# A change to a kernel

A Trainium2 kernel in raw Bass. Each change is traced through the code before it is run; then its result is given, and at the end why.

## The kernel

This version passes the check below. Parts that the changes do not touch are left out, as marked.

~~~python
import concourse.bass as bass
from concourse import mybir
from contextlib import ExitStack
F32 = mybir.dt.float32
BF16 = mybir.dt.bfloat16
I32 = mybir.dt.int32
ALU = mybir.AluOpType
ACT = mybir.ActivationFunctionType
# ... lines 9 to 15 stand in the diff
GPI = 2 * HALF
# ... lines 17 to 22 stand in the diff
EPS = 1e-5
SLOPE = 0.01
def ceil(a, b):
    return -(-a // b)
def build_gnn(nc, x, src, dst, W_pre, b_pre, W1, b1, W2, b2, W_post, b_post, weight, attn_l,
              attn_r, out):
    N, D = x.shape
    E = src.shape[0]
    HEADS, DH = attn_l.shape
    KH = D // P
    TILES = ceil(N, P)
    LAST = N - (TILES - 1) * P
    NP = TILES * P
    ITERS = ceil(E, CPI * P)
    CHUNKS = ITERS * CPI
    GROUPS = ITERS * GPI
# ... lines 39 to 41 left out
    RAW = ceil(CHUNKS, P)
    XW = D + HEADS
    BATCHES = TILES // FB
# ... lines 45 to 52 stand in the diff
    drows = nc.dram_tensor("drows", (TILES, P), F32).ap()
    dst_row = dst.rearrange("(a e) -> a e", a=1)
    with ExitStack() as ctx:
        def sb(name, shape, dt=F32):
            return ctx.enter_context(nc.sbuf_tensor(name, shape, dt))
        def sem(name):
            return ctx.enter_context(nc.semaphore(name))
        acc = sb("acc", [P, KH, NP])
# ... lines 61 to 77 stand in the diff
        hbase_i = sb("hbase_i", [1, HALVES], I32)
        stage = sb("stage", [P, 1], I32)
# ... lines 80 to 83 left out
        bc_bc = sb("bc_bc", [P, D])
        bp_bc = sb("bp_bc", [P, D])
        b1c = sb("b1c", [P, KH])
        b2c = sb("b2c", [P, KH])
# ... lines 88 to 95 stand in the diff
        tmp = xin1[:, 0:D].rearrange("p (k n) -> p k n", k=KH)
        z = xin1[:, D:2 * D].rearrange("p (k n) -> p k n", k=KH)
# ... lines 98 to 100 left out
        rs = sb("rs", [P, 2, 4, FB])
        drs = accf[:, 0:3 * TILES].rearrange("p (a t) -> p a t", a=3)
# ... lines 103 to 116 stand in the diff
        sr = sb("sr", [P, 3, FB])
        RW = RAW * P
# ... lines 119 to 123 left out
        CB = CHUNKS + 2 * CPI
        relb = accf[:, 5 * RW:5 * RW + CB // 2].bitcast(BF16)
        iotaw = accf[:, 5 * RW + CB // 2:5 * RW + CB // 2 + DWIN * CPH]
        assert 5 * RW + CB // 2 + DWIN * CPH <= NP
        wtmp = Gf[:, 0:2 * KH * D]
        wpT = wtmp[:, 0:KH * D].rearrange("p (k d) -> p k d", k=KH)
        w1s = wtmp[:, KH * D:].rearrange("p (k d) -> p k d", k=KH)
        misc = Gf[:, 2 * KH * D:]
# ... lines 132 to 134 left out
        prod = misc[:, 4 * D + 8:4 * D + 8 + KH * 2 * D].rearrange("p (k a d) -> p k a d", k=KH, a=2)
        chk = misc[:, 8 * D + 8:8 * D + 8 + 2 * CHUNKS].rearrange("p (a c) -> p a c", a=2)
# ... lines 137 to 143 stand in the diff
        pA = [ctx.enter_context(nc.psum_tensor(f"pA{i}", [P, 512], F32)) for i in range(2)]
        pT = [ctx.enter_context(nc.psum_tensor(f"pT{i}", [P, 512], F32)) for i in range(2)]
        pX = ctx.enter_context(nc.psum_tensor("pX", [P, 512], F32))
        picked = (pA[0], pA[1], pX, pD)
# ... lines 148 to 150 left out
        s_const = sem("s_const")
# ... lines 152 to 165 left out
        d_sel = [sem(f"d_sel{s}") for s in range(RING)]
# ... lines 167 to 184 left out
        p_h = sem("p_h")
        p_hT = sem("p_hT")
# ... lines 187 to 192 stand in the diff
        p_w = [sem("p_w0"), sem("p_w1")]
        p_dve = sem("p_dve")
        g_in = [sem(f"g_in{s}") for s in range(SLOTS)]
        g_sel = [sem(f"g_sel{s}") for s in range(RING)]
        g_agg = sem("g_agg")
        g_add = sem("g_add")
        c_dbc = sem("c_dbc")
# ... lines 200 to 205 stand in the diff
        c1_w = sem("c1_w")
        c2_x = sem("c2_x")
# ... lines 208 to 220 left out
        w_T = sem("w_T")
# ... lines 222 to 243 left out
        LEFT = FULL + (REST > 0) - (ITERS - 2) * CPI
        def gathered(c, u, s):
            last = (ITERS // 2 - 1) * CPG + min(max(LEFT - s * CPG, 0), CPG)
            if isinstance(u, int) and u == ITERS // 2 - 1:
                return 16 * (c + 1) * last
            return u * (16 * CPG) + (c * last + CPG) * 16
        def cols(t):
            return bass.ds(t * P, P)
# ... lines 252 to 263 left out
        def _(sp):
# ... lines 265 to 279 left out
            sp.dma_start(bp_bc[:, :], b_post.rearrange("(a d) -> a d", a=1).to_broadcast([P, D])).then_inc(s_wload, 16)
            for a, w in enumerate((attn_r, attn_l)):
                sp.dma_start(attn[:, a, :], w.rearrange("(a h) d -> a (h d)", a=1).to_broadcast([P, D])).then_inc(s_wload, 16)
            with nc.allow_non_contiguous_dma(reason="three bias columns of 256 values"):
                for o, i in ((b1c[:, :], b1), (b2c[:, :], b2), (bpre_c, b_pre)):
                    sp.dma_start(o, i.rearrange("(k p) -> p k", p=P)).then_inc(s_bload, 16)
            def load_batch(n, b, tiles):
                sp.dma_start(xin[:, b, 0:tiles, :],
                             x[bass.ds(n * (FB * P), tiles * P), :].rearrange("(t p) d -> p t d", p=P))\
                  .then_inc(p_x[b], 16)
            def store_batch(n, b):
                sp.dma_start(tab1[bass.ds(n * (FB * P), FB * P), :].rearrange("(t p) d -> p t d", p=P),
                             tab[:, b, :, :]).then_inc(p_w[b], 16)
# ... lines 293 to 295 left out
            sp.dma_start(dscr.rearrange("t p -> (t p)").unsqueeze(0), deg[0:1, :]).then_inc(s_dout, 16)
            sp.wait_ge(s_dout, 16)
            sp.dma_start(degr, dscr).then_inc(s_din, 16)
            def sequence(i, loads):
                for b in range(2):
# ... lines 301 to 303 left out
                    sp.wait_ge(p_tab, i * (2 * FB) + FB * (b + 1))
# ... lines 305 to 314 left out
            def load_dinv(t):
                sp.dma_start(dbc[:, :], drows[bass.ds(t, 1), :].to_broadcast([P, P])).then_inc(c_dbc, 16)
            load_dinv(0)
            with sp.Fori(0, TILES - 1) as t:
# ... lines 319 to 329 stand in the diff
                sp.dma_start(xtab[cols(t), :], xo[:, 0:XW]).then_inc(c2_w, 16)
                sp.dma_start(ltab[cols(t), :], xo[:, XW:XW + HEADS]).then_inc(c2_w, 16)
            with sp.Fori(0, TILES - 2) as t:
# ... lines 333 to 335 left out
                sp.dma_start(xin[:, 0, 0, :], x[cols(t + 1), :]).then_inc(c2_x, 16)
# ... lines 337 to 344 left out
            def store_out(b, q, tiles):
                sp.dma_start(out[bass.ds(b * FB * P, tiles * P), :].rearrange("(t p) d -> p t d", p=P),
# ... lines 347 to 350 left out
            def load_windows(b, q):
                _, at = nc.values_load_multi_w_load_instructions(
                    tbase_i[0:1, bass.ds(b * FB, FB)], engines=[mybir.EngineType.SP], min_val=0,
                    max_val=TOP,
                    skip_runtime_bounds_check_because="bases are node numbers, held where windows fit")
                for f in range(FB):
                    sp.dma_start(win[:, q, f, :], xtab[bass.ds(at[f], WIN), :]).then_inc(f_win[q], 16)
# ... lines 358 to 385 left out
        def _(pool):
            pool.memset(ones[:, :], 1.0)
            pool.memset(ones_b[:, :], 1.0)
            pool.memset(ident[:, :], 0.0).then_inc(s_const, 1)
            pool.iota(iota[:, :], [[1, P]], base=0, channel_multiplier=0,
                      allow_small_or_imprecise_dtypes=True).then_inc(s_const, 1)
            pool.wait_ge(s_const, 2)
            pool.affine_select(out=ident[:, :], in_=ident[:, :], compare_op=ALU.not_equal, fill=1.0,
                               base=0, pattern=[[-1, P]], channel_multiplier=1).then_inc(s_const, 1)
            pool.iota(gchk[:, 1, :].rearrange("p (i g) -> p i g", g=GPI), [[P, ITERS], [0, GPI]],
                      base=(1 - LAG) * P, channel_multiplier=0,
                      allow_small_or_imprecise_dtypes=True).then_inc(s_gate, 1)
            pool.iota(iotaw, [[1, DWIN], [0, CPH]], base=0, channel_multiplier=0,
                      allow_small_or_imprecise_dtypes=True).then_inc(s_iota, 1)
            pool.memset(deg, 1.0).then_inc(s_ones, 1)
            def gather(to, table, index):
                return pool.indirect_dma_start(out=to, out_offset=None, in_=table,
                                               in_offset=bass.IndirectOffsetOnAxis(ap=index, axis=0))
# ... lines 404 to 411 left out
                            gather(lg[:, q, t, :], ltab, fst[:, q, 1, t:t + 1]).then_inc(f_in[q], 16)
            pool.wait_ge(s_flag, 1)
            bad = pool.value_load(flag_i[0:1, 0:1], min_val=0, max_val=1)
            for q in range(2):
                pool.wait_ge(p_w[q], 16 * (BATCHES // 2))
            with pool.If(bad == 0):
                for c, table in enumerate((tab1, tab2)):
                    if c:
                        pool.wait_ge(c1_w, 16 * TILES + 16)
                    for k in range(GROUPS):
                        s = k % SLOTS
                        if k >= SLOTS:
                            pool.wait_ge(g_agg, c * GROUPS + k - SLOTS + 1)
                        for j in range(CPG):
                            n = k * CPG + j
                            if n < FULL + (REST > 0):
                                gather(G[:, s * CPG + j, :], table, idx[:, n:n + 1]).then_inc(g_in[s], 16)
                attention_rows(True)
            with pool.Else():
                for c, table in enumerate((tab1, tab2)):
                    if c:
                        pool.wait_ge(c1_w, 16 * TILES + 16)
                    with pool.Fori(0, FULL + (REST > 0)) as k:
                        hold(pool, "pool", w_idx, k + (c * (FULL + (REST > 0)) + 1))
                        gather(G[:, 0, :], table, stage[:, 0:1]).then_inc(w_in, 16)
                attention_rows(False)
        @block.scalar
        def _(act):
            def relu_ln(o, i, b, m):
                return act.activation(o, i, ACT.Relu, bias=nrm[:, b, 1, m:m + 1], scale=nrm[:, b, 0, m:m + 1])
# ... lines 442 to 444 left out
            root(0, FB, p_var, p_sd, 1)
            act.wait_ge(s_degc, 1)
# ... lines 447 to 453 stand in the diff
                        if m % FB == 0:
                            act.wait_ge(p_ln, i * 2 + m // FB + 1)
                        relu_ln(h[:, m % 2, :], xin[:, m // FB, m % FB, :], m // FB, m % FB).then_inc(p_h, 1)
                    if 1 <= m <= 2 * FB:
# ... lines 458 to 470 stand in the diff
            with act.Fori(1, BATCHES // 2 - 1) as i:
# ... lines 472 to 476 left out
            act.sem_inc(c1_w, 16)
# ... lines 478 to 486 left out
            def tile_rest(c, t):
                T = t + c * TILES
# ... lines 489 to 496 stand in the diff
                else:
                    root(0, 1, c2_var, c2_sd, t + 1)
                    act.wait_ge(c2_ln, t + 1)
                    relu_ln(h[:, 0, :].rearrange("p (k n) -> p k n", k=KH), acc[:, :, cols(t)], 0, 0)\
                        .then_inc(c2_h, 1)
                    act.wait_ge(c2_hT, t + 1)
                    act.copy(hT[:, 0, :, :].rearrange("p k n -> p (k n)"), pT[0][:, 0:D]).then_inc(c2_hTc, 1)
                    act.wait_ge(c2_w, t * 32 + 32)
                    act.wait_ge(c2_px, t + 1)
                    act.copy(xo[:, :], pX[:, 0:D + 2 * HEADS]).then_inc(c2_xo, 1)
            def put_f(b, q):
                act.copy(fst[:, q, 0, :], fdst[:, bass.ds(b * FB, FB)])
                act.copy(fst[:, q, 1, :], idx[:, bass.ds(b * FB, FB)]).then_inc(f_idx[q], 1)
# ... lines 510 to 512 left out
            def selT_copies(b, q):
                for part in range(2):
                    n = (CPG, FB - CPG)[part] * P
                    act.wait_ge(f_T, b * 2 + part + 1)
                    act.copy(selT[q][part][:, 0:n], agg[part][0:WIN, 0:n]).then_inc(f_Tc, 1)
            def rows(j, q, first, last):
                b = 2 * j + q
                if not (last and q):
                    selT_copies(b + 1, 1 - q)
                if not first:
                    act.wait_ge(f_ob, b - 1)
                for f in range(FB):
                    act.wait_ge(f_rows, b * FB + f + 1)
                    act.copy(xg[:, q, f, :], picked[f % 4][:, 0:XW]).then_inc(f_x, 1)
                    if f == 2 and not (first and q == 0):
                        exps(b - 1)
                        if not (last and q):
# ... lines 530 to 554 left out
            with act.If(bad == 0):
                for c in range(2):
                    with act.Fori(0, TILES - LAG) as t:
# ... lines 558 to 565 left out
            with act.Else():
                for c in range(2):
                    C = FULL + (REST > 0)
                    act.copy(stage[:, 0:1], idx[:, 0:1]).then_inc(w_idx, 1)
                    with act.Fori(1, C) as k:
                        act.wait_ge(w_done, k + c * C)
                        act.copy(stage[:, 0:1], idx[:, bass.ds(k, 1)]).then_inc(w_idx, 1)
# ... lines 573 to 577 left out
        def _(pe):
            def transposes(to, of, last):
# ... lines 580 to 585 stand in the diff
                    ins = pe.matmul(to[:, 0:n], lhsT(k), w[:, k, :], start=(k == 0), stop=(k == KH - 1))
                ins.then_inc(last, 1)
            pe.wait_ge(s_const, 3)
            pe.wait_ge(s_rawf, 2)
            n = 0
            for f in (rawf_s, rawf_d):
                for k in range(0, RAW, 4):
# ... lines 593 to 595 left out
                    for m in range(w):
                        ins = pe.transpose(agg[n % 2][:, m * P:(m + 1) * P],
                                           f[:, (k + m) * P:(k + m + 1) * P], ident[:, :])
                    ins.then_inc(s_rawT, 1)
                    n += 1
            pe.wait_ge(s_rawc, n)
            pe.matmul(pX[:, 0:GROUPS], ones[0:1, :], dstT[0:1, 0:CHUNKS:CPG], start=True, stop=True)\
# ... lines 603 to 606 left out
            for k in range(KH):
                for m in range(KH):
                    ins = pe.transpose(pT[k][:, m * P:(m + 1) * P], wpre[:, m, k * P:(k + 1) * P], ident[:, :])
            ins.then_inc(s_wT, 1)
            pe.wait_ge(s_wTc, 1)
            pe.wait_ge(s_bload, 48)
            for m in range(KH):
                for k in range(KH):
                    ins = pe.matmul(pA[m][:, 0:D], wpT[:, k, m * P:(m + 1) * P], w1s[:, k, :],
                                    start=(k == 0), stop=(k == KH - 1))
            for k in range(KH):
                ins = pe.matmul(pD[:, 0:D], bpre_c[:, k:k + 1].to_broadcast([P, P]), w1s[:, k, :],
                                start=(k == 0), stop=(k == KH - 1))
            ins.then_inc(s_wc, 1)
            pe.wait_ge(s_flag, 1)
            bad = pe.value_load(flag_i[0:1, 0:1], min_val=0, max_val=1)
            with pe.If(bad == 0):
                with pe.Fori(0, HALVES // DEG) as u:
                    for n in range(DEG):
                        q = n % RING
                        pe.wait_ge(d_sel[q], u * (DEG // RING) + (n // RING + 1))
                        pe.wait_ge(d_add, u * DEG + (n + 1))
                        for j in range(CPH):
                            ins = pe.matmul(agg[q % 2][0:1, 0:DWIN], ones_b[:, 0:1], selb[:, q, :, j],
                                            start=(j == 0), stop=(j == CPH - 1))
                        ins.then_inc(d_agg, 1)
            pe.wait_ge(s_din, 16)
            pe.transpose(pX[:, 0:TILES], degr, ident[0:TILES, 0:TILES]).then_inc(s_degT, 1)
            pe.wait_ge(s_dinv, 1)
# ... lines 636 to 642 stand in the diff
                    if 1 <= m <= 2 * FB:
# ... lines 644 to 653 stand in the diff
            pe.wait_ge(p_acc, TILES)
            def project(c, t):
                pe.wait_ge(c_z, t + (c * TILES + 2))
                dense(pA[0], lambda k: z[:, k, :], (Wp if c else W2s)[:, :, :], c_a)
# ... lines 658 to 664 stand in the diff
            def attention(c, t):
                if c:
                    pe.wait_ge(c2_hTc, t + 1)
                    dense(pX, lambda k: hT[:, 0, k, :], Wx[:, :, :], c2_px)
            def consume(c, t):
                for step in (project, turn, attention):
                    step(c, t)
            def group(c, i, r, g, u):
                s = 2 * r + g // HALF
                if g % HALF == 0:
                    pe.wait_ge(g_sel[s], u + staged(c, s))
                pe.wait_ge(g_in[r * GPI + g], gathered(c, u, r * GPI + g))
# ... lines 677 to 686 stand in the diff
                for part in range(2):
# ... lines 688 to 695 stand in the diff
                if not (last and q):
                    transpose_sel(b + 1, j + q, 1 - q)
                pe.wait_ge(f_Tc, b * 2 + 2)
                pe.wait_ge(f_win[q], j * (16 * FB) + 16 * FB)
                for f in range(FB):
                    before = f - 2 if f < 3 else f - 3
                    pe.wait_ge(f_x, b * FB + (before + 4))
                    pe.matmul(picked[f % 4][:, 0:XW], selT[q][f // CPG][:, (f % CPG) * P:(f % CPG + 1) * P],
# ... lines 704 to 710 stand in the diff
                                order[g](c, i - LAG)
                            if g < GPI:
                                group(c, i, r, g, u)
                    iterations(pe, iteration, True)
                    for step, t in ((project, 2), (turn, 2), (project, 1), (attention, 2), (turn, 1), (attention, 1)):
                        step(c, TILES - t)
# ... lines 717 to 724 left out
            with pe.Else():
                for c in range(2):
# ... lines 727 to 733 stand in the diff
        def _(dve):
            class Chain:
                def __init__(self, sem, at=0):
                    self.sem, self.at = sem, at
                def __call__(self, ins, more=0, apart=False):
                    self.at += 1
                    ins.then_inc(self.sem, 1)
# ... lines 741 to 743 left out
                        dve.wait_ge(self.sem, self.at + more)
            link = Chain(s_dve)
# ... lines 746 to 751 stand in the diff
            n = 0
            for which in range(2):
                for k in range(0, RAW, 4):
                    w = min(min(4, RAW - k) * P, CHUNKS - k * P)
                    dve.wait_ge(s_rawT, n + 1)
                    to = dstT if which else idx
                    dve.tensor_copy(to[:, k * P:k * P + w], agg[n % 2][:, 0:w]).then_inc(s_rawc, 1)
# ... lines 759 to 762 left out
            link(dve.tensor_scalar(base_bc[:, :], pX[:, 0:GROUPS], float(TOP), None, ALU.min))
            link(dve.tensor_copy(base_i[0:1, :], base_bc[0:1, :]))
            relv = rel[:, 0:CHUNKS].rearrange("p (g j) -> p g j", j=CPG)
            link(dve.tensor_tensor(relv, dstT[:, 0:CHUNKS].rearrange("p (g j) -> p g j", j=CPG),
                                   base_bc[:, :].unsqueeze(2).to_broadcast([P, GROUPS, CPG]), ALU.subtract))
            relv = relb[:, 0:CHUNKS].rearrange("p (g j) -> p g j", j=CPH)
            link(dve.tensor_tensor(relv, dstT[:, 0:CHUNKS].rearrange("p (g j) -> p g j", j=CPH),
                                   base_bc[:, 0:GROUPS:HALF].unsqueeze(2).to_broadcast([P, HALVES, CPH]),
                                   ALU.subtract))
            link(dve.tensor_copy(hbase_i[0:1, :], base_bc[0:1, 0:GROUPS:HALF]))
            link(dve.tensor_copy(tbase_i[0:1, :].rearrange("p (g j) -> p g j", j=CPG),
                                 base_bc[0:1, 0:ceil(TILES, CPG)].unsqueeze(2).to_broadcast([1, ceil(TILES, CPG), CPG])))
            for a, (r, last) in enumerate(((rel, WIN - 1), (relb, DWIN - 1))):
                link(dve.scalar_tensor_tensor(out=chk[:, a, :], in0=r[:, 0:CHUNKS], scalar=float(last),
                                              in1=r[:, 0:CHUNKS], op0=ALU.subtract, op1=ALU.mult))
            link(dve.tensor_tensor(chk[:, 0, :], chk[:, 0, :], chk[:, 1, :], ALU.max))
            if CHUNKS > FULL + (REST > 0):
                link(dve.memset(chk[:, 0, FULL + (REST > 0):], 0.0))
            if REST:
                assert REST % 32 == 0
# ... lines 783 to 787 left out
            link(dve.tensor_reduce(fsum[:, 1:2], gchk[:, 0, 0:ceil(E, CPG * P)], axis=AX.X, op=ALU.add))
            dve.tensor_tensor(fsum[:, 4:5], fsum[:, 0:1], fsum[:, 1:2], ALU.add).then_inc(s_viol, 1)
            dve.wait_ge(s_vsum, 1)
            dve.tensor_scalar(flag_i[0:1, 0:1], pX[0:1, 0:1], 0.0, None, ALU.is_gt).then_inc(s_flag, 1)
            for r in (rel, relb):
# ... lines 793 to 798 left out
            for k in range(KH):
                ins = dve.tensor_copy(wpT[:, k, :], pT[k][:, 0:D])
            ins.then_inc(s_wTc, 1)
            dve.wait_ge(s_flag, 1)
            bad = dve.value_load(flag_i[0:1, 0:1], min_val=0, max_val=1)
            def polish(to, r, v, t, step):
                step(dve.tensor_tensor(t, r, r, ALU.mult))
                step(dve.tensor_tensor(t, t, v, ALU.mult))
                step(dve.tensor_scalar(t, t, -0.5, 1.5, ALU.mult, ALU.add))
                step(dve.tensor_tensor(to, r, t, ALU.mult))
            def variance(b, n, var):
                dve.tensor_scalar(rs[:, b, 0, 0:n], mv[:, b, 0:n, 1], EPS, None, ALU.add).then_inc(var, 1)
            def rstd(b, n, sd, at, link, last):
# ... lines 812 to 814 left out
                dve.scalar_tensor_tensor(out=nrm[:, b, 1, 0:n], in0=mv[:, b, 0:n, 0], scalar=-1.0,
                                         in1=nrm[:, b, 0, 0:n], op0=ALU.mult, op1=ALU.mult).then_inc(last, 1)
            def moments(b, tiles, of, chain, more):
                for m in tiles:
                    for k in range(KH):
                        ins = dve.bn_stats(stats[:, m, k, :], of(m, k))
                chain(ins, more, apart=True)
                for m in tiles:
                    ins = dve.bn_aggr(mv[:, b, m, :], stats[:, m, :, :])
                return ins
            def of_batch(b):
                return lambda m, k: xin[:, b, m, k * P:(k + 1) * P]
            PAIRS = [range(m, min(m + 2, FB)) for m in range(0, FB, 2)]
            dve.wait_ge(p_x[0], 16)
            chain = Chain(p_dve)
            for pair in PAIRS:
                ins = moments(0, pair, of_batch(0), chain, 0)
            chain(ins)
            variance(0, FB, p_var)
            rstd(0, FB, p_sd, 1, chain, p_ln)
            assert chain.at == 10
            dve.wait_ge(s_wc, 1)
            for m in range(KH):
                dve.tensor_copy(Wc[:, m, :], pA[m][:, 0:D])
            dve.tensor_copy(bc_bc[:, :], pD[:, 0:D])
            for k in range(KH):
                for a in range(2):
                    ins = dve.tensor_tensor(prod[:, k, a, :], Wx[:, k, 0:D], attn[:, a, :], ALU.mult)
            link(ins)
            for k in range(KH):
                for a in range(2):
                    o = D + a * HEADS
                    ins = dve.tensor_reduce(Wx[:, k, o:o + HEADS],
                                            prod[:, k, a, :].rearrange("p (h d) -> p h d", h=HEADS),
                                            axis=AX.X, op=ALU.add)
            ins.then_inc(s_wcc, 1)
# ... lines 851 to 860 stand in the diff
                    max_val=TOP,
                    skip_runtime_bounds_check_because="bases are node numbers, held where windows fit")
                return values
            with dve.If(bad == 0):
                def select_b(k, q):
                    dve.tensor_tensor(selb[:, q, :, :],
                                      relb[:, bass.ds(k * CPH, CPH)].unsqueeze(1).to_broadcast([P, DWIN, CPH]),
                                      iotab[:, :, :], ALU.is_equal).then_inc(d_sel[q], 1)
                for q in range(RING):
                    select_b(q, q)
                dve.sem_inc(d_add, 2)
                with dve.Fori(0, HALVES // DEG) as u:
                    for n in range(DEG):
                        q = n % RING
                        if q == 0:
                            at = windows(u * DEG + n, RING, hbase_i)
                        dve.wait_ge(d_agg, u * DEG + (n + 1))
                        dve.wait_ge(d_add, u * DEG + (n + 2))
                        dve.tensor_tensor(acc[0:1, 1, bass.ds(at[q], DWIN)], acc[0:1, 1, bass.ds(at[q], DWIN)],
                                          agg[q % 2][0:1, 0:DWIN], ALU.add).then_inc(d_add, 1)
                        select_b(u * DEG + (n + RING), q)
                dve.wait_ge(d_add, HALVES + 2)
            with dve.Else():
                with dve.Fori(0, E) as e:
                    n = dve.value_load(dst_row[0:1, bass.ds(e, 1)], min_val=0, max_val=N - 1)
                    dve.tensor_scalar(acc[0:1, 1, bass.ds(n, 1)], acc[0:1, 1, bass.ds(n, 1)], 1.0, None, ALU.add)\
# ... lines 887 to 892 left out
            link(dve.reciprocal(drs[:, 1, :], drs[:, 1, :]))
            polish(dinv[:, :], drs[:, 1, :], drs[:, 0, :], drs[:, 2, :], link)
# ... lines 895 to 911 stand in the diff
                    for b, at in ((1, 0), (0, 9)):
                        if b == 0 and last:
                            continue
                        if m == at:
                            dve.wait_ge(p_x[b], 16 * i + (16 if b else 32) + (16 if b and last else 0))
                        if at <= m < at + len(PAIRS):
                            ins = moments(b, PAIRS[m - at], of_batch(b), chain, more)
                            if m == at + len(PAIRS) - 1:
                                chain(ins, more)
# ... lines 921 to 923 left out
                assert chain.at == (10 if last else 20)
# ... lines 925 to 928 left out
            def scaled(c, t):
                T = t + c * TILES
                dve.wait_ge(c_dbc, T * 16 + 16)
# ... lines 932 to 940 stand in the diff
                    chain(dve.tensor_tensor(tsb[:, 0, :], xin[:, 0, 0, :], bp_bc[:, :], ALU.add), more)
                    dve.wait_ge(c_a, T + 1)
                    chain(dve.tensor_tensor(acc[:, :, cols(t)],
                                            pA[0][:, 0:D].rearrange("p (k n) -> p k n", k=KH),
                                            tsb[:, 0, :].rearrange("p (k n) -> p k n", k=KH), ALU.add), more)
                    dve.sem_inc(c2_x1, 1)
                    chain(moments(0, range(1), lambda m, k: acc[:, k, cols(t)], chain, more), more)
                    variance(0, 1, c2_var)
# ... lines 949 to 957 stand in the diff
                more = j * 16
                for q in range(2):
# ... lines 960 to 965 left out
                    chain(dve.tensor_tensor(sm[:, 0, :, :], xg[:, q, :, D:XW], lg[:, q, :, :], ALU.add), more)
                    chain(dve.scalar_tensor_tensor(out=sm[:, 1, :, :], in0=sm[:, 0, :, :], scalar=SLOPE,
                                                   in1=sm[:, 0, :, :], op0=ALU.mult, op1=ALU.max), more)
                    chain(dve.tensor_reduce(sr[:, 0, :], sm[:, 1, :, :], axis=AX.X, op=ALU.max), more)
                    dve.tensor_tensor(sm[:, 2, :, :], sm[:, 1, :, :],
                                      sr[:, 0, :].unsqueeze(2).to_broadcast([P, FB, HEADS]), ALU.subtract)\
                       .then_inc(f_sh, 1)
                    if fast and not last:
# ... lines 974 to 976 left out
                    chain(dve.tensor_reduce(sr[:, 1, :], sm[:, 3, :, :], axis=AX.X, op=ALU.add), more)
                    chain(dve.reciprocal(sr[:, 2, :], sr[:, 1, :]), more)
                    chain(dve.tensor_tensor(sm[:, 4, :, :], sm[:, 3, :, :],
                                            sr[:, 2, :].unsqueeze(2).to_broadcast([P, FB, HEADS]), ALU.mult), more)
                    chain(dve.tensor_tensor(wt.rearrange("p f (h d) -> p f h d", h=HEADS),
                                            xg[:, q, :, 0:D].rearrange("p f (h d) -> p f h d", h=HEADS),
                                            sm[:, 4, :, :].unsqueeze(3).to_broadcast([P, FB, HEADS, DH]), ALU.mult), more)
                    chain(dve.tensor_reduce(att[:, :, :], wt[:, :, :].rearrange("p f (h d) -> p f d h", h=HEADS),
                                            axis=AX.X, op=ALU.add), more)
                    if not first:
                        dve.wait_ge(f_out[q], 16 * j)
                    for k in range(KH):
                        ins = dve.tensor_tensor(
                            ob[:, q, :, k * P:(k + 1) * P].rearrange("p f (r d) -> p f r d", d=DH),
                            acc[:, k, bass.ds(b * (FB * P), FB * P)].rearrange("p (f r d) -> p f r d", f=FB, d=DH),
                            att[:, :, :].unsqueeze(2).to_broadcast([P, FB, P // DH, DH]), ALU.add)
                    ins.then_inc(f_ob, 1)
                assert chain.at == 16
            with dve.If(bad == 0):
                dve.sem_inc(g_add, 2)
                for c in range(2):
                    if c:
                        dve.wait_ge(c1_acc, TILES)
                    for q in range(2):
                        select(sel, 0, q, q, g_sel[q])
                    def iteration(i, r, consuming, u=0):
                        if consuming:
                            dve.wait_ge(g_add, i * GPI + (c * GROUPS + 2))
                            scaled(c, i - LAG)
                        at = windows(i * GPI, GPI)
                        for g in range(GPI):
                            if g % HALF == 0:
# ... lines 1009 to 1014 stand in the diff
                            dve.wait_ge(g_add, n + 2)
                            dve.tensor_tensor(acc[:, :, bass.ds(at[g], WIN)], acc[:, :, bass.ds(at[g], WIN)],
                                              agg[g % 2][:, 0:KH * WIN].rearrange("p (k n) -> p k n", k=KH),
# ... lines 1018 to 1026 stand in the diff
                select_f(2, 0)
                attend(0, True, True)
# ... lines 1029 to 1031 left out
            with dve.Else():
                C = FULL + (REST > 0)
                for c in range(2):
                    if c:
                        dve.wait_ge(c1_acc, TILES)
                    def edges(k, n):
                        dve.wait_ge(w_T, k + (c * C + 1))
                        dve.tensor_copy(tmp[:, :, :], pT[0][:, 0:D].rearrange("p (k n) -> p k n", k=KH))\
                           .then_inc(w_c, 1)
                        hold(dve, "dve", w_c, k + (c * C + 1))
                        with dve.Fori(0, n) as j:
                            d = dve.value_load(dst_row[0:1, bass.ds(k * P + j, 1)], min_val=0, max_val=N - 1)
                            dve.tensor_tensor(acc[:, :, bass.ds(d, 1)], acc[:, :, bass.ds(d, 1)],
                                              tmp[:, :, bass.ds(j, 1)], ALU.add).then_inc(w_add, 1)
# ... lines 1046 to 1048 left out
                        edges(k, P)
                    if REST:
# ... lines 1051 to 1056 stand in the diff
                    attend(j, False, False)
_INS = ["x", "src", "dst", "L0_gnn_W_pre", "L0_gnn_b_pre", "L0_gnn_W1", "L0_gnn_b1", "L0_gnn_W2",
        "L0_gnn_b2", "L0_gnn_W_post", "L0_gnn_b_post", "L1_gnn_weight", "L1_gnn_attn_l",
        "L1_gnn_attn_r"]
def kernel(**inputs):
# ... lines 1062 to 1067 left out
    for name in _INS:
        a = _np.ascontiguousarray(inputs[name])
        arrays[f"in_{name}_dram"] = a
        args.append(nc.dram_tensor(f"in_{name}_dram", a.shape, _mybir.dt.from_np(a.dtype), kind="ExternalInput").ap())
    args.append(nc.dram_tensor("out_0_dram", inputs["x"].shape, F32, kind="ExternalOutput").ap())
# ... lines 1073 to 1075 left out
~~~

## The check

Each version is built for the chip and then run in the instruction-level simulator with its race detector on. The run must end, and the outputs must be finite and agree with the reference within bounds. A version can fail by a data race, a semaphore race, a deadlock, NaN or inf, wrong values, a read of memory that it has not written, or a refusal by the build. The simulator fills memory that was never written with NaN and refuses most reads of bytes that still belong to an earlier tile.

## Change 1, to the kernel above

~~~diff
--- before.py
+++ after.py
@@ -9,7 +9,7 @@
 AX = mybir.AxisListType
 P = 128
 CPG = 4
-WIN = 80
+WIN = 48
 DWIN = 80
 DEG = 28
 HALF = 2
@@ -17,6 +17,7 @@
 CPH = CPG * HALF
 CPI = 2 * CPH
 RING = 4
+PIECES = 3
 SLOTS = 2 * GPI
 LAG = 2
 FB = 7
@@ -45,8 +46,9 @@
     TOP = NP - max(WIN, DWIN)
     assert TILES % (2 * FB) == 0 and ITERS == TILES and KH == 2 and HEADS * DH == D
     assert HALVES % DEG == 0 and DEG % RING == 0 and RAW * P >= CHUNKS and GROUPS <= 512 and ITERS % 2 == 0 and LAG == 2
-    tab1 = nc.dram_tensor("tab1", (NP, D), F32).ap()
-    tab2 = nc.dram_tensor("tab2", (NP, D), F32).ap()
+    PW = PIECES * D
+    tab1 = nc.dram_tensor("tab1", (NP, PW), BF16).ap()
+    tab2 = nc.dram_tensor("tab2", (NP, PW), BF16).ap()
     xtab = nc.dram_tensor("xtab", (NP, XW), F32).ap()
     ltab = nc.dram_tensor("ltab", (NP, HEADS), F32).ap()
     dscr = nc.dram_tensor("dscr", (TILES, P), F32).ap()
@@ -61,17 +63,22 @@
         accf = acc[:, :, :].rearrange("p h n -> p (h n)")
         idx = sb("idx", [P, CHUNKS + CPI], I32)
         fdst = sb("fdst", [P, TILES], I32)
-        rel = sb("rel", [P, CHUNKS + CPI])
+        rel = sb("rel", [P, CHUNKS + CPI], BF16)
         base_i = sb("base_i", [1, GROUPS], I32)
         base_bc = sb("base_bc", [P, GROUPS])
         iota = sb("iota", [P, P])
         ident = sb("ident", [P, P])
+        ident_b = sb("ident_b", [P, P], BF16)
         ones = sb("ones", [P, P])
         ones_b = sb("ones_b", [P, P], BF16)
         dinv = sb("dinv", [P, TILES])
-        G = sb("G", [P, RING * CPH, D])
-        sel = sb("sel", [P, RING * CPH, WIN])
-        selb = sel[:, :, :].rearrange("p j w -> p (j w)")[:, 0:RING * CPH * DWIN // 2].bitcast(BF16)\
+        G = sb("G", [P, RING * CPH, PW], BF16)
+        GF = RING * CPH * PW // 2
+        Gf = G[:, :, :].rearrange("p j d -> p (j d)").bitcast(F32)
+        sel = sb("sel", [P, RING, WIN, CPH], BF16)
+        self_ = sel[:, :, :, :].rearrange("p s w j -> p (s w j)")[:, 0:2 * FB * WIN]\
+            .rearrange("p (f w) -> p f w", w=WIN)
+        selb = Gf[:, GF - RING * CPH * DWIN // 2:GF].bitcast(BF16)\
             .rearrange("p (s w j) -> p s w j", s=RING, j=CPH)
         iotab = sb("iotab", [P, DWIN, CPH], BF16)
         tbase_i = sb("tbase_i", [1, ceil(TILES, CPG) * CPG], I32)
@@ -88,8 +95,9 @@
         xin = sb("xin", [P, 2, FB, D])
         h = sb("h", [P, 2, D])
         hT = sb("hT", [P, 2, KH, P])
-        tsb = sb("tsb", [P, 2, D])
-        tab = sb("tab", [P, 2, FB, D])
+        tsb = sb("tsb", [P, 4, D])
+        tab = Gf[:, 0:2 * FB * PW // 2].bitcast(BF16).rearrange("p (b f d) -> p b f d", b=2, f=FB)
+        tabs = sb("tabs", [P, PW], BF16)
         drow = sb("drow", [P, P])
         dbc = sb("dbc", [P, P])
         xin1 = xin[:, 1, :, :].rearrange("p t d -> p (t d)")
@@ -103,14 +111,13 @@
         degr = accf[0:TILES, 4 * TILES:4 * TILES + P]
         nrm = sb("nrm", [P, 2, 2, FB])
         flag_i = sb("flag_i", [1, 1], I32)
-        Gf = G[:, :, :].rearrange("p j d -> p (j d)")
         xg = Gf[:, 0:2 * FB * XW].rearrange("p (q f w) -> p q f w", q=2, f=FB)
         win = Gf[0:WIN, 2 * FB * XW:4 * FB * XW].rearrange("p (q f w) -> p q f w", q=2, f=FB)
-        assert 2 * WIN >= DWIN and 4 * FB * XW <= RING * CPH * D and CPG <= FB <= 2 * CPG and 2 * FB <= RING * CPH
+        wt = Gf[:, 4 * FB * XW:4 * FB * XW + FB * D].rearrange("p (f d) -> p f d", f=FB)
+        att = Gf[:, 4 * FB * XW + FB * D:4 * FB * XW + FB * (D + DH)].rearrange("p (f d) -> p f d", f=FB)
+        assert 4 * FB * XW + FB * (D + DH) <= GF and CPG <= FB <= 2 * CPG and 2 * FB <= RING * CPH
         ob = xin
         selT = [[a[0:WIN, :, :].rearrange("p k d -> p (k d)") for a in pair] for pair in ((W2s, Wp), (Wc, Wx))]
-        wt = tab[:, 0, :, :]
-        att = tab[:, 1, :, 0:DH]
         lg = sb("lg", [P, 2, FB, HEADS])
         fst = sb("fst", [P, 2, 2, FB], I32)
         sm = sb("sm", [P, 6, FB, HEADS])
@@ -137,7 +144,7 @@
         gchk = misc[:, 8 * D + 8 + 2 * CHUNKS:8 * D + 8 + 2 * CHUNKS + 2 * GROUPS]\
             .rearrange("p (a c) -> p a c", a=2)
         fsum = misc[:, 8 * D + 8 + 2 * CHUNKS + 2 * GROUPS:8 * D + 16 + 2 * CHUNKS + 2 * GROUPS]
-        assert 2 * KH * D + 8 * D + 16 + 2 * CHUNKS + 2 * GROUPS <= RING * CPH * D
+        assert 2 * KH * D + 8 * D + 16 + 2 * CHUNKS + 2 * GROUPS <= GF - RING * CPH * DWIN // 2
         deg = acc[0:1, 1, :]
         agg = [ctx.enter_context(nc.psum_tensor(f"agg{i}", [P, 512], F32)) for i in range(2)]
         pD = ctx.enter_context(nc.psum_tensor("pD", [P, 512], F32))
@@ -187,6 +194,9 @@
         p_hTc = sem("p_hTc")
         p_a = sem("p_a")
         p_t = sem("p_t")
+        p_hi = sem("p_hi")
+        p_rest = sem("p_rest")
+        p_mid = sem("p_mid")
         p_tab = sem("p_tab")
         p_tT = sem("p_tT")
         p_acc = sem("p_acc")
@@ -200,6 +210,9 @@
         c_tmp = sem("c_tmp")
         c_z = sem("c_z")
         c_a = sem("c_a")
+        c1_hi = sem("c1_hi")
+        c1_rest = sem("c1_rest")
+        c1_mid = sem("c1_mid")
         c1_tab = sem("c1_tab")
         c1_tT = sem("c1_tT")
         c1_acc = sem("c1_acc")
@@ -319,11 +332,11 @@
                 sp.wait_ge(c_tmp, t + 1)
                 load_dinv(t + 1)
                 sp.wait_ge(c1_tab, t + 1)
-                sp.dma_start(tab2[cols(t), :], tab[:, 0, 0, :]).then_inc(c1_w, 16)
+                sp.dma_start(tab2[cols(t), :], tabs[:, :]).then_inc(c1_w, 16)
             sp.wait_ge(c_tmp, TILES)
             load_dinv(0)
             sp.wait_ge(c1_tab, TILES)
-            sp.dma_start(tab2[cols(TILES - 1), :], tab[:, 0, 0, :]).then_inc(c1_w, 16)
+            sp.dma_start(tab2[cols(TILES - 1), :], tabs[:, :]).then_inc(c1_w, 16)
             sp.dma_start(xin[:, 0, 0, :], x[0:P, :]).then_inc(c2_x, 16)
             def store_x(t):
                 sp.wait_ge(c2_xo, t + 1)
@@ -447,7 +460,7 @@
             act.activation(drs[:, 1, :], drs[:, 0, :], ACT.Sqrt).then_inc(s_droot, 1)
             def sequence(i, first, last):
                 done = i * (2 * FB)
-                for m in range(2 * FB + 2):
+                for m in range(2 * FB + 3):
                     if m == 5:
                         root(1, FB, p_var, p_sd, i * 2 + 2)
                     if m < 2 * FB:
@@ -458,13 +471,17 @@
                         act.wait_ge(p_hT, done + m)
                         act.copy(hT[:, (m - 1) % 2, :, :].rearrange("p k n -> p (k n)"),
                                  pT[(m - 1) % 2][:, 0:D]).then_inc(p_hTc, 1)
-                    if m >= 2:
+                    if 2 <= m <= 2 * FB + 1:
                         n = m - 2
                         if n % FB == 0 and not first:
                             act.wait_ge(p_w[n // FB], 16 * i)
                         act.wait_ge(p_t, done + n + 1)
-                        act.activation(tab[:, n // FB, n % FB, :], tsb[:, n % 2, :], ACT.Copy,
-                                       scale=dinv[:, bass.ds(i * (2 * FB) + n, 1)]).then_inc(p_tab, 1)
+                        act.activation(tab[:, n // FB, n % FB, 0:D], tsb[:, n % 4, :], ACT.Copy,
+                                       scale=dinv[:, bass.ds(i * (2 * FB) + n, 1)]).then_inc(p_hi, 1)
+                    if m >= 3:
+                        n = m - 3
+                        act.wait_ge(p_rest, done + n + 1)
+                        act.copy(tab[:, n // FB, n % FB, D:2 * D], tsb[:, n % 4, :]).then_inc(p_mid, 1)
                     if m == 2 * FB - 1 and not last:
                         root(0, FB, p_var, p_sd, i * 2 + 3)
             sequence(0, True, False)
@@ -489,8 +506,10 @@
                 if c == 0:
                     act.wait_ge(c1_w, t * 16 + 16)
                     act.wait_ge(c_a, T + 1)
-                    act.activation(tab[:, 0, 0, :], pA[0][:, 0:D], ACT.Copy,
-                                   scale=dinv[:, bass.ds(t, 1)]).then_inc(c1_tab, 1)
+                    act.activation(tabs[:, 0:D], pA[0][:, 0:D], ACT.Copy,
+                                   scale=dinv[:, bass.ds(t, 1)]).then_inc(c1_hi, 1)
+                    act.wait_ge(c1_rest, t + 1)
+                    act.copy(tabs[:, D:2 * D], tsb[:, 0, :]).then_inc(c1_mid, 1)
                     act.wait_ge(c1_tT, t + 1)
                     act.copy(acc[:, :, cols(t)], pT[0][:, 0:D].rearrange("p (k n) -> p k n", k=KH))\
                        .then_inc(c1_acc, 1)
@@ -580,6 +599,12 @@
                 for k in range(KH):
                     ins = pe.transpose(to[:, k * P:(k + 1) * P], of(k), ident[:, :])
                 ins.then_inc(last, 1)
+            def unsplit(to, of, last):
+                for k in range(KH):
+                    for p in range(PIECES):
+                        ins = pe.matmul(to[:, k * P:(k + 1) * P], of(p * D + k * P), ident_b[:, :],
+                                        start=(p == 0), stop=(p == PIECES - 1))
+                ins.then_inc(last, 1)
             def dense(to, lhsT, w, last):
                 n = w.shape[-1]
                 for k in range(KH):
@@ -636,7 +661,7 @@
             pe.transpose(pX[0:TILES, 0:P], dinv[:, :], ident[:, :]).then_inc(s_dinvT, 1)
             def sequence(i):
                 done = i * (2 * FB)
-                for m in range(2 * FB + 2):
+                for m in range(2 * FB + 4):
                     if m < 2 * FB:
                         pe.wait_ge(p_h, done + m + 1)
                         transposes(pT[m % 2], lambda k: h[:, m % 2, k * P:(k + 1) * P], p_hT)
@@ -644,10 +669,10 @@
                         q = (m - 1) % 2
                         pe.wait_ge(p_hTc, done + m)
                         dense(pA[q], lambda k: hT[:, q, k, :], Wc[:, :, :], p_a)
-                    if m >= 2:
-                        n = m - 2
+                    if m >= 4:
+                        n = m - 4
                         pe.wait_ge(p_tab, done + n + 1)
-                        transposes(agg[n % 2], lambda k: tab[:, n // FB, n % FB, k * P:(k + 1) * P], p_tT)
+                        unsplit(agg[n % 2], lambda o: tab[:, n // FB, n % FB, o:o + P], p_tT)
             pe.wait_ge(s_wcc, 1)
             with pe.Fori(0, BATCHES // 2) as i:
                 sequence(i)
@@ -658,7 +683,7 @@
             def turn(c, t):
                 if c == 0:
                     pe.wait_ge(c1_tab, t + 1)
-                    transposes(pT[0], lambda k: tab[:, 0, 0, k * P:(k + 1) * P], c1_tT)
+                    unsplit(pT[0], lambda o: tabs[:, o:o + P], c1_tT)
                 else:
                     pe.wait_ge(c2_h, t + 1)
                     transposes(pT[0], lambda k: h[:, 0, k * P:(k + 1) * P], c2_hT)
@@ -677,10 +702,12 @@
                 pe.wait_ge(g_add, i * GPI + (c * GROUPS + g + 1))
                 first = 2 * r * CPH + g * CPG
                 for k in range(KH):
-                    for j in range(first, first + CPG):
-                        ins = pe.matmul(agg[g % 2][:, k * WIN:(k + 1) * WIN],
-                                        G[:, j, k * P:(k + 1) * P], sel[:, j, :],
-                                        start=(j == first), stop=(j == first + CPG - 1))
+                    for j in range(CPG):
+                        for p in range(PIECES):
+                            o = p * D + k * P
+                            ins = pe.matmul(agg[g % 2][:, k * WIN:(k + 1) * WIN], G[:, first + j, o:o + P],
+                                            sel[:, s, :, g % HALF * CPG + j],
+                                            start=(j + p == 0), stop=(j == CPG - 1 and p == PIECES - 1))
                 ins.then_inc(g_agg, 1)
             def transpose_sel(b, k, q, first=False):
                 hold(pe, "pe", f_sel[q], k + 1)
@@ -688,8 +715,8 @@
                     if not first:
                         hold(pe, "pe", f_Tc, b * 2 - 1 + part)
                     for f in range(part * CPG, (CPG, FB)[part]):
-                        ins = pe.transpose(agg[part][0:WIN, (f - part * CPG) * P:(f - part * CPG + 1) * P],
-                                           sel[:, q * FB + f, :], ident[:, :])
+                        ins = pe.matmul(agg[part][0:WIN, (f - part * CPG) * P:(f - part * CPG + 1) * P],
+                                        self_[:, q * FB + f, :], ident_b[:, :], start=True, stop=True)
                     ins.then_inc(f_T, 1)
             def pick(j, q, last):
                 b = 2 * j + q
@@ -704,7 +731,7 @@
                               win[:, q, f, :], start=True, stop=True).then_inc(f_rows, 1)
             with pe.If(bad == 0):
                 for c in range(2):
-                    order = ({1: project, 2: turn}, {1: project, 3: turn, 4: attention})[c]
+                    order = ({1: project, 3: turn}, {1: project, 3: turn, 4: attention})[c]
                     def iteration(i, r, consuming, u=0):
                         for g in range(GPI + 1):
                             if consuming and g in order:
@@ -727,7 +754,7 @@
                     C = FULL + (REST > 0)
                     with pe.Fori(0, C) as k:
                         pe.wait_ge(w_in, k * 16 + (c * C + 1) * 16)
-                        transposes(pT[0], lambda m: G[:, 0, m * P:(m + 1) * P], w_T)
+                        unsplit(pT[0], lambda o: G[:, 0, o:o + P], w_T)
                     with pe.Fori(0, TILES) as t:
                         consume(c, t)
         @block.vector
@@ -746,6 +773,8 @@
             dve.memset(raw_s, 0)
             dve.memset(raw_d, 0).then_inc(s_pad, 1)
             dve.memset(idx[:, CHUNKS:], 0)
+            dve.wait_ge(s_const, 3)
+            dve.tensor_copy(ident_b[:, :], ident[:, :])
             dve.wait_ge(s_edges, 32 * (1 + (FULL % P > 0) + (REST > 0)))
             dve.tensor_copy(rawf_s, raw_s).then_inc(s_rawf, 1)
             dve.tensor_copy(rawf_d, raw_d).then_inc(s_rawf, 1)
@@ -851,10 +880,9 @@
             dve.wait_ge(s_wcc, 1)
             dve.wait_ge(s_ones, 1)
             def select(to, i, s, q, last):
-                dve.tensor_tensor(to[:, s * CPH:(s + 1) * CPH, :],
-                                  rel[:, bass.ds(i * CPI + q * CPH, CPH)].unsqueeze(2).to_broadcast([P, CPH, WIN]),
-                                  iota[:, 0:WIN].unsqueeze(1).to_broadcast([P, CPH, WIN]),
-                                  ALU.is_equal).then_inc(last, 1)
+                dve.tensor_tensor(to[:, s, :, :],
+                                  rel[:, bass.ds(i * CPI + q * CPH, CPH)].unsqueeze(1).to_broadcast([P, WIN, CPH]),
+                                  iotab[:, 0:WIN, :], ALU.is_equal).then_inc(last, 1)
             def windows(g, n, bases=base_i):
                 _, values = nc.values_load_multi_w_load_instructions(
                     bases[0:1, bass.ds(g, n)], engines=[mybir.EngineType.DVE], min_val=0,
@@ -895,17 +923,29 @@
             dve.sem_inc(s_dinv, 1)
             dve.wait_ge(s_dinvT, 1)
             dve.tensor_copy(drow[0:TILES, :], pX[0:TILES, 0:P]).then_inc(s_drow, 1)
+            def rest(to, of, t, hi, last):
+                dve.scalar_tensor_tensor(out=to, in0=of, scalar=dinv[:, bass.ds(t, 1)], in1=hi,
+                                         op0=ALU.mult, op1=ALU.subtract).then_inc(last, 1)
             def sequence(i, last):
                 done = i * (2 * FB)
                 chain = Chain(p_dve)
                 more = i * 20 + 10
-                for m in range(2 * FB + 2):
+                for m in range(2 * FB + 4):
                     if 1 <= m <= 2 * FB:
                         q = (m - 1) % 2
                         dve.wait_ge(p_a, done + m)
-                        dve.tensor_tensor(tsb[:, q, :], pA[q][:, 0:D], bc_bc[:, :], ALU.add).then_inc(p_t, 1)
-                    if m >= 2:
+                        dve.tensor_tensor(tsb[:, (m - 1) % 4, :], pA[q][:, 0:D], bc_bc[:, :], ALU.add).then_inc(p_t, 1)
+                    if 2 <= m <= 2 * FB + 1:
                         n = m - 2
+                        dve.wait_ge(p_hi, done + n + 1)
+                        rest(tsb[:, n % 4, :], tsb[:, n % 4, :], done + n, tab[:, n // FB, n % FB, 0:D], p_rest)
+                    if 3 <= m <= 2 * FB + 2:
+                        n = m - 3
+                        dve.wait_ge(p_mid, done + n + 1)
+                        dve.tensor_tensor(tab[:, n // FB, n % FB, 2 * D:PW], tsb[:, n % 4, :],
+                                          tab[:, n // FB, n % FB, D:2 * D], ALU.subtract).then_inc(p_tab, 1)
+                    if m >= 4:
+                        n = m - 4
                         dve.wait_ge(p_tT, done + n + 1)
                         dve.tensor_copy(acc[:, :, cols(done + n)],
                                         agg[n % 2][:, 0:D].rearrange("p (k n) -> p k n", k=KH)).then_inc(p_acc, 1)
@@ -932,9 +972,17 @@
                 dve.wait_ge(c_z, T + 1)
                 dve.tensor_tensor(tmp[:, :, :], acc[:, :, cols(t)],
                                   dbc[:, :].unsqueeze(1).to_broadcast([P, KH, P]), ALU.mult).then_inc(c_tmp, 1)
+            def split(c, t):
+                if c == 0:
+                    dve.wait_ge(c1_hi, t + 1)
+                    rest(tsb[:, 0, :], pA[0][:, 0:D], t, tabs[:, 0:D], c1_rest)
             def residual(c, t):
                 T = t + c * TILES
-                if c:
+                if c == 0:
+                    dve.wait_ge(c1_mid, t + 1)
+                    dve.tensor_tensor(tabs[:, 2 * D:PW], tsb[:, 0, :], tabs[:, D:2 * D], ALU.subtract)\
+                       .then_inc(c1_tab, 1)
+                else:
                     chain = Chain(c2_dve)
                     more = t * 9
                     dve.wait_ge(c2_x, 16 * t + 16)
@@ -949,9 +997,9 @@
                     rstd(0, 1, c2_sd, t + 1, lambda x: chain(x, more), c2_ln)
                     assert chain.at == 9
             def select_f(b, q):
-                dve.tensor_tensor(sel[:, q * FB:(q + 1) * FB, :],
+                dve.tensor_tensor(self_[:, q * FB:(q + 1) * FB, :],
                                   rel[:, bass.ds(b * FB, FB)].unsqueeze(2).to_broadcast([P, FB, WIN]),
-                                  iota[:, 0:WIN].unsqueeze(1).to_broadcast([P, FB, WIN]),
+                                  iotab[:, 0:WIN, 0].unsqueeze(1).to_broadcast([P, FB, WIN]),
                                   ALU.is_equal).then_inc(f_sel[q], 1)
             def attend(j, first, fast, last=False):
                 chain = Chain(f_dve)
@@ -1009,6 +1057,8 @@
                                 s = 2 * (1 - r) + g // HALF
                                 select(sel, i + 1, s, g // HALF, g_sel[s])
                             if consuming and g == 1:
+                                split(c, i - LAG)
+                            if consuming and g == 2 - c:
                                 residual(c, i - LAG)
                             n = i * GPI + (c * GROUPS + g)
                             dve.wait_ge(g_agg, n + 1)
@@ -1018,9 +1068,11 @@
                                               ALU.add).then_inc(g_add, 1)
                     iterations(dve, iteration)
                     dve.wait_ge(g_add, (c + 1) * GROUPS + 2)
-                    for step in (scaled, residual):
-                        for t in (TILES - 2, TILES - 1):
-                            step(c, t)
+                    for t in (TILES - 2, TILES - 1):
+                        scaled(c, t)
+                    for t in (TILES - 2, TILES - 1):
+                        split(c, t)
+                        residual(c, t)
                 for q in range(2):
                     select_f(q, q)
                 dve.wait_ge(f_T, 2)
@@ -1051,6 +1103,7 @@
                         edges(FULL, REST)
                     with dve.Fori(0, TILES) as t:
                         scaled(c, t)
+                        split(c, t)
                         residual(c, t)
                 attend(0, True, False)
                 with dve.Fori(1, BATCHES // 2) as j:
~~~

### Trace

1. Hunks in diff order.
- `WIN` becomes 48; `PIECES = 3`; `PW = 768` with D = 256 (KH = 2, P = 128).
- `tab1`, `tab2` become BF16 rows of PW.
- `rel` becomes BF16; new `ident_b`; `G` becomes BF16 [P, 32, 768]; `Gf` is its F32 view, GF = 12288 words; `sel` becomes BF16 [P, 4, 48, 8] with view `self_`; `selb` moves to the tail of `Gf`.
- `tsb` gets 4 slots; `tab` moves from its own buffer into `Gf[:, 0:5376]`; new `tabs`.
- `wt`, `att` move into `Gf`; asserts change.
- New semaphores `p_hi`, `p_rest`, `p_mid`, `c1_hi`, `c1_rest`, `c1_mid`.
- SP stores `tabs` to `tab2`.
- ACT writes high and middle pieces, in the prologue and in `tile_rest`.
- PE gains `unsplit`, a lag of 4, bf16 `group` and `transpose_sel`; `turn` moves to g = 3.
- DVE builds `ident_b`, has a new `select`, `rest`, `split`, `residual`, and a new tail order.

2. Space. `G` grows 32768 to 49152 B, `sel` falls 10240 to 3072, `tab` drops 14336, `tsb` adds 2048, `tabs` 1536, `ident_b` 256, and `rel` halves. The net is negative, so space is no issue.

3. Window size and bf16 `rel`. Valid values are 0 to 47, exact in bf16, and the check `(r-47)*r` keeps its sign after rounding. `TOP` still uses max(48, 80), so a clipped last base could give `rel` above 47. Would that corrupt anything? It raises `flag_i` and takes the Else branch, which is a complete path. N is not printed, so which branch runs is open.

4. Operands. `unsplit` multiplies `of(p * D + k * P)` by `ident_b`, both bf16, into fp32 PSUM. `start=(p == 0)` opens k = 0 and closes it before k = 1 starts in the same bank; clearing bits leaves data, as the Trainium skill's PSUM page states. `group` starts at j+p = 0 and stops at j = 3, p = 2; its `sel[:, s, :, g % HALF * CPG + j]` matches what `select` writes. `transpose_sel` yields [48, 128] from a [P, 48] stationary operand. `rest` has one PSUM input at most. All legal. `ident_b` is written after `s_const` 3, long before PE's first use behind `s_wcc`.

5. Prologue ring. Tile n: DVE writes `tsb[n%4]` at m = n+1, ACT writes high at n+2, DVE `rest` at n+2, ACT middle at n+3, DVE low at n+3 (`p_tab`), PE `unsplit` at n+4, DVE copy at n+4. First trip n = 0: `p_t` 1, `p_hi` 1, `p_rest` 1, `p_mid` 1, `p_tab` 1, `p_tT` 1, each waited by the next actor. Slot reuse by n+4 comes at m = n+5, after the reads. Last trip n = 13: ACT reaches m = 16 and PE, DVE reach m = 17; the ranges cover it. `agg[n%2]`: PE writes n after `p_tab` n, which DVE issues after copying n-2 at m = n+2. `pA`: `p_hTc` m follows ACT's `p_t` wait for n = m-3, hence the DVE read. No cycle and no bank conflict here.

6. First-phase tile loop. DVE: `split` at g = 1, `residual` at g = 2. PE: `project` at g = 1, `turn` at g = 3. ACT: `c1_hi`, wait `c1_rest`, `c1_mid`, wait `c1_tT`. Does DVE block PE? Group 0 precedes `project`, which releases `c_a`, then `c1_hi`, then `split`. PE group 2 needs only add 0, and `turn` needs `c1_tab`, issued before add 2, which needs group 2, already issued. It moves. `tabs` for t+1 is written by ACT after `c1_tT` for t; `pA[0]` is rewritten only after `turn`, which waits `c1_tab`. The tail runs scaled, scaled, split, residual, split, residual against PE's project, turn, project, turn, which matches.

7. Moved `selb`. Words 11008 to 12288; the assert keeps `misc` below 11008, and `tab` ends at 5376. DVE's trailing `select_b` writes are followed on DVE's FIFO by work that leads to `p_w`, so gathers come later. Closed.

8. Moved `tab` against its old occupants. `wtmp` and `misc` lie under it. ACT's first write waits `p_t`, behind `p_a`, behind PE's `pe.wait_ge(s_wcc, 1)`, which follows the last reads of `w1s` and `prod`. Closed.

9. Moved `tab` against its next occupant, the gathers. Pool waits `p_w[q]` at `16 * (BATCHES // 2)`, then writes `G[:, s * CPG + j, :]`. Chunk c occupies words 384c to 384c+384, and `tab` tile n (0 to 13) occupies words 384n to 384n+384: the same bytes. For slots k below 8 there is no `g_agg` wait. Who still reads `tab`? SP's store (done, by `p_w`), DVE's `rest` and low-piece subtraction (ordered before `p_tab`), and PE's `unsplit`.

What does `p_w` imply about `unsplit`? SP stores batch 1 after `p_tab` reaches the last 2·FB. DVE issues that last `p_tab` (n = 13) at m = 16, before the `p_tT` wait in that same trip. The last `p_tT` DVE has waited by then is at m = 15, for n = 11. So PE reads of tiles 0 to 11 are ordered before the final store, but tiles 12 and 13 are not.

PE's wait for those is `pe.wait_ge(p_tab, done + n + 1)`, the same event that releases the store. After it, PE and the SP, DMA, Pool chain run in parallel. The gathers k = 3, j = 0 and 1 write chunks 12 and 13. Neither `p_tT` nor `p_acc` is waited on by Pool in the printed lines; `pe.wait_ge(p_acc, TILES)` holds only PE. Before the change `tab` was a separate buffer and Pool's `p_w` wait guarded the DRAM table.

Can an earlier gather close it? They are independent indirect DMAs, and none waits for PE. The Else branch also issues its gathers without a PE wait at the start, but only into chunk 0, whose reader is ordered.

10. Unprinted lines. SP's lines 301 to 303 and 305 to 314 stand around the store; a wait there on `p_tT` or `p_acc` would close step 9. None is visible, and the old code needed none.

11. Attention phase. `wt` and `att` start beyond `win`, asserted below GF; DVE writes them after all `g_add`, so the group reads are done. `self_` uses 672 of 1536 columns, written after the same wait. No fault.

12. Weighing. Arithmetic, waits and operands hold. The forecast rests on step 9: PE reads of `tab` tiles 12 and 13 in the last prologue trip and Pool's gathers into the same bytes have no ordering edge. In time the store and a dozen gathers probably come later than the reads, so values would likely survive; a detector that demands an edge should report it. The remaining doubt is the unprinted SP lines and a detector that looks only at time overlap. A data race is the expected failure.

Verdict before the run: it fails with a data race (chance of passing: 36 in 100).

### Result

The version failed with a data race.

~~~text
RaceCondition: Single-core race (core 0)
WRITE(G) without proper synchronization with prior op READ(G) which is PE instruction #2577, but this WRITE is only synchronized with PE instructions through #2576. The current op is SDMA packets on SWDGE queue 0 (qPoolDynamic) engines 0,1,2,3,4,5,6,7,8,9,10,11,12,13,14,15 (#12 on engine 0).
Prior Instruction I-12440 :  PE Matmult wait:S[p_tab]>=R[PE_tmp_12392] out=[dt.float32@agg0_set:[[512, 128], [1, 128]]] in=[dt.bfloat16@ident_b_set:[[128, 128], [1, 128]], dt.bfloat16@G_set+9216:[[24576, 128], [1, 128]]] start_tensor_calc=True stop_tensor_calc=False tile_size=(128, 128) tile_position=(0, 0) 
Current Instruction I-599 :  PL DMACopy out=[dt.bfloat16@G_set+9216:[[24576, 128], [1, 768]]] in=[dt.bfloat16@tab1_set:[[768, 12544], [1, 768]], dt.int32@idx_set+12:[[1584, 128], [1, 1]], R[Pool_last_index_597]] queue=qPoolDynamic mode=Copy oob_is_err=True cce_op=AluOpType.bypass single_packet=False ant_dge_precooked=False  update:S[g_in3]+=16
~~~

## Trying a fix

Step 9 found it: PE #2577 is `unsplit`'s first read of `tab` tile 12, at `G` offset 9216 = 12 * 768, and Pool's gather into `g_in3` overwrites it. Pool must wait for every `p_tT`; one wait before its branch covers tile 13 and both paths.

~~~diff
--- before.py
+++ after.py
@@ -428,4 +428,5 @@
             for q in range(2):
                 pool.wait_ge(p_w[q], 16 * (BATCHES // 2))
+            pool.wait_ge(p_tT, TILES)
             with pool.If(bad == 0):
                 for c, table in enumerate((tab1, tab2)):
~~~

Each `unsplit` of the prologue increments `p_tT` once, on its last matmul, so `TILES` covers all reads of `tab` before any gather is issued. The `p_w` waits still cover the stores. The printed prologue needs no gather, so the new wait should close no cycle. No space is added. The main doubt is a second fault, in the reused `G` words of the attention phase or in left-out lines; the printed orderings there appear sound. Chance of passing: 85 in 100.

The patched version passed the check.

The run confirms that the wait cures the reported fault, and the check found no second one; the patched version was not run on a chip. "Pool's gather into `g_in3`" is wrong: `g_in3` is the semaphore that the gather raises, and the gather writes into chunk 12 of `G`. "Pool must wait for every `p_tT`" is too strong: `p_acc` at `TILES` would do as well, since DVE raises it after its `p_tT` wait. The wait gives up the overlap of the gathers into chunks 0 to 11 with the last `unsplit` steps, and the Else path did not need it.

## Why change 1 failed

The rule that decides the case is the message's own: a write must be synchronized with the prior read of the same bytes. Before the change `tab` was a buffer of its own. Gathers into `G` never touched the `tab` tiles that PE's prologue transposes read, so for `tab` a wait on the finished stores was enough.

On a chip no wait orders the two either, and the Trainium skill's architecture overview calls unsynced concurrent access a real hazard. The store and earlier gathers likely give PE time, so actual harm is unclear.

The trace in hindsight. The forecast was right, for the right cause; step 9 decided it.

One detail in step 9 is false: "the same event that releases the store" holds for tile 13 only. PE waits for `done + 13` on tile 12, while the final store needs `done + 14`, one increment later. The missing order is unaffected.

Step 10 rested on left-out SP lines; the message shows that no order through them reached the read. Step 3 left the branch open; the gather's `g_in3` shows that the fast one ran. Step 12's timing remark is a guess that stays untested. The trace named no second fault, and the run of the patched version showed none.

To carry over. When a buffer is moved onto memory that a later write fills, here a DMA, list every access to the old contents and check that a wait, or a chain of waits, orders each before that write. A store's completion semaphore covers another engine's read only where such a chain puts the read before it, as it did here for tiles 0 to 11 but not for 12 and 13.
